# A change to a kernel

A Trainium2 kernel in raw Bass. Each change is traced through the code before it is run; then its result is given, and at the end why.

## The inputs

From the reference program:

~~~python
kernel_name = 'mk_gnn_ffn_d4_gnn_r8_e359c9'
~~~

The reference program's inputs, by name, type and shape:

~~~text
x: float32 [1250, 1024]
src: int32 [20000]
dst: int32 [20000]
edge_type_8: int32 [20000]
edge_weight: float32 [20000]
L0_gnn_rms_w: float32 [1024]
L0_gnn_W_down: float32 [1024, 256]
L0_gnn_Wl: float32 [256, 256]
L0_gnn_Wr: float32 [256, 256]
L0_gnn_att: float32 [4, 64]
L0_gnn_W_up: float32 [256, 1024]
L0_ffn_W_in: float32 [1024, 512]
L0_ffn_b_in: float32 [512]
L0_ffn_W_out: float32 [512, 1024]
L0_ffn_b_out: float32 [1024]
L1_gnn_weight: float32 [8, 1024, 1024]
L1_gnn_root: float32 [1024, 1024]
L1_gnn_bias: float32 [1024]
L1_gnn_w_gate: float32 [2048, 1024]
L1_gnn_b_gate: float32 [1024]
L1_ffn_ternary_weight: int32 [1024, 1024]
L1_ffn_bias: float32 [1024]
L1_ffn_act_scale: float32 []
L2_gnn_W: float32 [1024, 1024]
L2_gnn_a: float32 [1, 2048]
L2_ffn_clip_x: float32 [1]
L2_ffn_clip_down: float32 [1]
L2_ffn_w_gate: float32 [352, 1024]
L2_ffn_w_up: float32 [352, 1024]
L2_ffn_w_down: float32 [1024, 352]
L3_gnn_wenc: float32 [500, 1024]
L3_gnn_benc: float32 [500]
L3_gnn_wdec: float32 [1024, 500]
L3_gnn_bdec: float32 [1024]
L3_gnn_conv_weight: float32 [500, 500]
L3_gnn_lin_weight: float32 [500, 500]
L3_ffn_w1: float32 [8, 1024, 512]
L3_ffn_b1: float32 [8, 512]
L3_ffn_w2: float32 [8, 512, 1024]
L3_ffn_b2: float32 [8, 1024]
L3_ffn_wr: float32 [1024, 8]
L3_ffn_br: float32 [8]
~~~

## The kernel

This version passes the check below. Parts that the changes do not touch are left out, as marked.

~~~python
from contextlib import ExitStack
import concourse.bass as bass
from concourse import mybir
F32 = mybir.dt.float32
BF16 = mybir.dt.bfloat16
I32 = mybir.dt.int32
ALU = mybir.AluOpType
ACT = mybir.ActivationFunctionType
AX = mybir.AxisListType
RMAX = bass.bass_isa.ReduceOp.max
N = 1250
R = 125
T = N // R
D = 1024
KC = D // 128
# ... lines 16 to 18 left out
LANES = 4
NT = -(-((E + T * (SLOT - 1)) // SLOT) // LANES) * LANES
NR = 8
COLS = [(0, 417), (417, 834), (834, 1250)]
ROUND = 12582912.0
FLOOR = 0.5 - 1.0 / 256
FAR = 1.0e30
ds = bass.ds
SRC, DST, YROW, CROW, LOC, WGT, TYP, REC = 0, 1, 2, 3, 4, 5, 6, 8
def semaphore(nc, st, name, pool_dma=False):
# ... lines 29 to 36 left out
def lanes(nc, st, name, n=2, pool_dma=False):
    return [semaphore(nc, st, f"{name}{u}", pool_dma) for u in range(n)]
def steps(eng, n, body, after=0):
    first = isinstance(after, int) and after == 0
    if first:
        body(0)
    with eng.Fori(1 if first else 0, n) as i:
        body(i)
def unless_first(eng, sem, value):
    if not (isinstance(value, int) and value == 0):
        eng.wait_ge(sem, value)
# ... lines 48 to 53 left out
            def _(sp):
                for dst, src in edge_inputs:
                    sp.dma_start(dst, src).then_inc(K.edges_in, 16)
                sp.dma_start(K.X[:, :, :], K.x_dram.rearrange("(t p) d -> p t d", p=R)).then_inc(K.x_in, 16)
                sp.wait_ge(K.x_in, 16)
            @block.vector
            def _(dve):
                dve.memset(K.ones[:, :], 1.0).then_inc(ones_set, 1)
                dve.wait_ge(consts_set, 3)
                dve.tensor_copy(K.identb[:, :], K.ident[:, :])
                for h in range(4):
                    dve.tensor_copy(K.ident4b[:, h, :], K.ident[:, :])
            @block.gpsimd
            def _(pool):
                pool.wait_ge(ones_set, 1)
                pool.affine_select(out=K.ident[:, :], in_=K.ones[:, :], compare_op=ALU.is_equal, fill=0.0,
                                   base=0, pattern=[[-1, 128]], channel_multiplier=1).then_inc(consts_set, 1)
                pool.affine_select(out=K.upper[:, :], in_=K.ones[:, :], compare_op=ALU.is_gt, fill=0.0,
                                   base=0, pattern=[[1, 128]], channel_multiplier=-1).then_inc(consts_set, 1)
                pool.iota(K.count[:, :], pattern=[[1, NT]], base=0, channel_multiplier=0,
                          allow_small_or_imprecise_dtypes=True).then_inc(consts_set, 1)
def sort_edges(nc, K, key, records, tile_node, table, name):
    with ExitStack() as st:
        sb = lambda n, s, d=F32: st.enter_context(nc.sbuf_tensor(f"{name}_{n}", s, d))
        sem = lambda n: semaphore(nc, st, f"{name}_{n}")
        key_f = sb("key_f", [R, EP])
        group = sb("group", [R, EP])
# ... lines 81 to 90 left out
        blank = sb("blank", [SLOT, NT, REC], I32)
        ps = st.enter_context(nc.psum_tensor(f"{name}_ps", [128, 2, 512], F32))
        totals_set, ranks_ready, pos_ready = sem("totals_set"), sem("ranks_ready"), sem("pos_ready")
        blank_set, table_blank, loaded, sending = sem("blank_set"), sem("table_blank"), sem("loaded"), sem("sending")
# ... lines 95 to 98 left out
        with nc.Block() as block:
# ... lines 100 to 177 left out
                def step(i):
                    for u in range(LANES):
                        unless_first(dve, lane_sent[u], i * 16)
                        dve.tensor_copy(lane[:, u, :], pay[:, ds(i * LANES + u, 1), :].rearrange("p a c -> p (a c)")
                                        ).then_inc(lane_full[u], 1)
                steps(dve, EP // LANES, step)
            @block.tensor
            def _(pe):
                pe.wait_ge(totals_set, 1)
                pe.matmul(ps[0:R, 0, 0:T], K.upper[0:R, 0:R], total[:, :], start=True, stop=True)
                pe.matmul(ps[:, 1, 0:T], K.ones[0:R, :], total[:, :], start=True, stop=True).then_inc(ranks_ready, 1)
            @block.gpsimd
            def _(pool):
                pool.wait_ge(table_blank, 16)
                with pool.Fori(0, EP // LANES) as i:
                    for u in range(LANES):
                        pool.wait_ge(lane_full[u], i + 1)
                        pool.sem_inc(sending, 1)
# ... lines 196 to 198 left out
            def _(sp):
                sp.wait_ge(blank_set, 1)
# ... lines 201 to 262 left out
def divide_rows(dve, x, mean, rstd, sd_high, sd_low, work, out, turned, i):
# ... lines 264 to 268 left out
    unless_first(dve, turned, i)
    dve.scalar_tensor_tensor(out=out, in0=q, scalar=4097.0, in1=q, op0=ALU.mult, op1=ALU.subtract)
    dve.drain()
    dve.scalar_tensor_tensor(out=high, in0=q, scalar=4097.0, in1=out, op0=ALU.mult, op1=ALU.subtract)
    dve.drain()
    dve.tensor_tensor(out, q, high, ALU.subtract)
    for half, part in ((sd_high, high), (sd_high, out), (sd_low, high), (sd_low, out)):
        dve.drain()
# ... lines 277 to 283 stand in the diff
        stats = sb("stats", [R, T, 2, 6])
        mv = sb("mv", [R, T, 2])
        var = sb("var", [R, T])
        sd = sb("sd", [R, T])
        rows = sb("rows", [R, 2, D])
        rms_sd, root = sb("rms_sd", [R, T]), sb("root", [R, T])
        temps, top, most = sb("temps", [R, 6, T]), sb("top", [R, 2, T]), sb("most", [128, 1])
        topped = sem("topped")
        if precise:
            sums, work = sb("sums", [R, 32]), sb("work", [R, 3, D])
            sd_high, sd_low = sb("sd_high", [R, T]), sb("sd_low", [R, T])
        rms_w = sb("rms_w", [128, KC])
# ... lines 296 to 302 stand in the diff
                if rms is not None:
                    with nc.allow_non_contiguous_dma(reason="one column per chunk"):
                        sp.dma_start(rms_w[:, :], rms.rearrange("(c p) -> p c", p=128)).then_inc(rms_in, 16)
                for dst, src, s in prefetch:
# ... lines 307 to 312 stand in the diff
                with dve.Fori(0, T) as t:
                    x = K.X[:, ds(t, 1), :].rearrange("p a d -> p (a d)")
                    for h in range(2):
                        dve.bn_stats(stats[:, ds(t, 1), h, :].rearrange("p a d -> p (a d)"), x[:, 512 * h:512 * (h + 1)])
# ... lines 317 to 320 left out
                if precise:
                    for t in range(T):
                        row = K.X[:, t, :]
# ... lines 324 to 346 left out
                if magnitude is not None:
# ... lines 348 to 358 left out
                    dve.tensor_reduce(most[0:R, :], top[:, 1, :], AX.X, ALU.max).then_inc(topped, 1)
# ... lines 360 to 380 left out
                def step(i):
                    for u in range(2):
                        t = ds(i * 2 + u, 1)
                        x = K.X[:, t, :].rearrange("p a d -> p (a d)")
                        if precise:
                            divide_rows(dve, x, K.mean[:, t], K.rstd[:, t], sd_high[:, t], sd_low[:, t], work, rows[:, u, :],
# ... lines 387 to 392 stand in the diff
            if magnitude is not None:
                @block.gpsimd
                def _(pool):
                    pool.wait_ge(topped, 1)
                    pool.partition_all_reduce(magnitude[:, :], most[:, :], 128, RMAX)
            @block.tensor
            def _(pe):
                def step(i):
                    for u in range(2):
                        unless_first(pe, emptied[u], i)
                        pe.wait_ge(rows_full[u], i + 1)
                        for k in range(KC):
                            last = pe.transpose(ps[u][:, k // 4, (k % 4) * R:(k % 4 + 1) * R],
                                                rows[:, u, 128 * k:128 * (k + 1)], K.ident[0:R, 0:R])
                        last.then_inc(turned[u], 1)
                steps(pe, T // 2, step)
            @block.scalar
            def _(act):
# ... lines 411 to 416 left out
                with act.Fori(0, T // 2) as i:
                    for u in range(2):
                        act.wait_ge(turned[u], i + 1)
                        if rms is None:
                            for h in range(2):
                                last = act.activation(XT[:, 4 * h:4 * h + 4, ds((i * 2 + u) * R, R)],
                                                      ps[u][:, h, 0:4 * R].rearrange("p (c r) -> p c r", c=4), ACT.Copy)
                        else:
                            for k in range(KC):
                                last = act.activation(XT[:, k, ds((i * 2 + u) * R, R)],
                                                      ps[u][:, k // 4, (k % 4) * R:(k % 4 + 1) * R], ACT.Copy,
                                                      scale=rms_w[:, k:k + 1])
                        last.then_inc(emptied[u], 1)
def rows_product(nc, name, lhs, weights, width, consume, loaded=(), out_width=0, tables=(), fetch=None, prefetch=()):
    with ExitStack() as st:
        sb = lambda n, s, d=F32: st.enter_context(nc.sbuf_tensor(f"{name}_{n}", s, d))
        kp = [a.shape[0] for a in lhs]
        left = [sb(f"left{n}", [a.shape[0], 2, a.shape[1], R], a.dtype) for n, a in enumerate(lhs)]
        banks = -(-width // 512)
        ps = [st.enter_context(nc.psum_tensor(f"{name}_ps{u}", [R, 512 * banks], F32)) for u in range(2)]
        out = sb("out", [R, 2, out_width]) if tables else None
        rows_in = sb("rows_in", [R, 2, fetch.shape[1]]) if fetch is not None else None
        fetched = lanes(nc, st, f"{name}_fetched")
        left_full, multiplied, consumed, stored = (lanes(nc, st, f"{name}_{n}")
                                                   for n in ("left_full", "multiplied", "consumed", "stored"))
        with nc.Block() as block:
            @block.scalar
            def _(act):
                def step(i):
                    for u in range(2):
                        unless_first(act, multiplied[u], i)
                        for n, a in enumerate(lhs):
                            last = act.activation(left[n][:, u, :, :], a[:, :, ds((i * 2 + u) * R, R)], ACT.Copy)
                        last.then_inc(left_full[u], 1)
                steps(act, T // 2, step)
            @block.tensor
            def _(pe):
                for s, v in loaded:
                    pe.wait_ge(s, v)
                def step(i):
                    for u in range(2):
                        unless_first(pe, consumed[u], i)
                        pe.wait_ge(left_full[u], i + 1)
                        for b in range(banks):
                            cols = slice(512 * b, min(width, 512 * (b + 1)))
                            todo = [(n, k) for n, a in enumerate(lhs) for k in range(a.shape[1])]
                            for n, k in todo:
                                last = pe.matmul(ps[u][:, cols], left[n][:, u, k, :], weights[n][:, k, cols],
                                                 start=(n, k) == todo[0], stop=(n, k) == todo[-1])
                        last.then_inc(multiplied[u], 1)
                steps(pe, T // 2, step)
            @block.vector
            def _(dve):
                def step(i):
                    for u in range(2):
# ... lines 472 to 474 left out
                        if fetch is not None:
                            dve.wait_ge(fetched[u], (i + 1) * 16)
                        dve.wait_ge(multiplied[u], i + 1)
                        consume(dve, i * 2 + u, u, ps[u], out, rows_in).then_inc(consumed[u], 1)
                steps(dve, T // 2, step)
            @block.sync
            def _(sp):
# ... lines 482 to 485 left out
                if fetch is not None:
                    for u in range(2):
                        sp.dma_start(rows_in[:, u, :], fetch[u * R:(u + 1) * R, :]).then_inc(fetched[u], 16)
                if tables:
                    with sp.Fori(0, T // 2) as i:
                        for u in range(2):
                            sp.wait_ge(consumed[u], i + 1)
# ... lines 493 to 504 left out
        ps = [st.enter_context(nc.psum_tensor(f"{name}_ps{u}", [128, 512], F32)) for u in range(4)]
        multiplied, finished = sem("multiplied"), sem("finished")
        parts = [(m, c) for m in range(n_chunks) for c in cols]
# ... lines 508 to 521 left out
            def _(act):
                for j, (m, (c0, c1)) in enumerate(parts):
                    act.wait_ge(multiplied, j + 1)
                    finish(act, m, c0, c1, ps[j % 4][0:chunk, 0:c1 - c0]).then_inc(finished, 1)
            @block.sync
            def _(sp):
                for dst, src, s in prefetch:
                    sp.dma_start(dst, src).then_inc(s, 16)
def turn_matrices(nc, K, name, jobs, loaded=()):
# ... lines 531 to 533 left out
        ps = [st.enter_context(nc.psum_tensor(f"{name}_ps{u}", [128, 512], dt)) for u in range(4)]
        turned, copied = sem("turned"), sem("copied")
        parts = [(src, dst, cp, c, b) for src, dst, cp in jobs for c in range(src.shape[2] // cp)
                 for b in range(0, src.shape[1], 4)]
        ident = K.ident if dt == F32 else K.identb
# ... lines 539 to 552 left out
            def _(dve):
                for j, (src, dst, cp, c, b) in enumerate(parts):
                    rp, nb = src.shape[0], min(4, src.shape[1] - b)
                    dve.wait_ge(turned, j + 1)
                    dve.tensor_copy(dst[:, c, b * rp:(b + nb) * rp], ps[j % 4][0:cp, 0:nb * rp]).then_inc(copied, 1)
# ... lines 558 to 562 left out
        index = st.enter_context(nc.sbuf_tensor(f"{name}_index", [SLOT, LANES, 4], I32))
        banks = -(-width // 512)
        ps = [st.enter_context(nc.psum_tensor(f"{name}_ps{u}", [R, 512 * banks], F32)) for u in range(2)]
        fetching, indexed = sem("fetching"), lanes(nc, st, f"{name}_indexed", LANES)
        gathered = lanes(nc, st, f"{name}_gathered", LANES, pool_dma=True)
        prepared, middled, built, multiplied = (lanes(nc, st, f"{name}_{n}", LANES) for n in
                                                ("prepared", "middled", "built", "multiplied"))
        absorbed = lanes(nc, st, f"{name}_absorbed")
        STEPS = NT // LANES
# ... lines 572 to 604 left out
                def take(i, u):
                    b = dve.value_load(tile_node[0:1, ds(i * LANES + u, 1)], min_val=0, max_val=T - 1)
                    dve.drain()
                    dve.wait_ge(multiplied[u], i + 1)
                    absorb(dve, b, ps[u % 2]).then_inc(absorbed[u % 2], 1)
# ... lines 610 to 627 left out
                def _(act):
                    with act.Fori(0, STEPS) as i:
                        for u in range(LANES):
                            act.wait_ge(prepared[u], i + 1)
                            middle(act, i * LANES + u, u).then_inc(middled[u], 1)
            @block.tensor
            def _(pe):
                def step(i):
                    for u in range(LANES):
                        unless_first(pe, absorbed[u % 2], i * 2 + u // 2)
                        pe.wait_ge(built[u], i + 1)
                        pe.wait_ge(gathered[u], (i + 1) * (16 * n_cols))
                        products(pe, u, ps[u % 2]).then_inc(multiplied[u], 1)
                steps(pe, STEPS, step)
def turn_rows(nc, K, name, produce, cp, chunks, dst):
    with ExitStack() as st:
        rows = st.enter_context(nc.sbuf_tensor(f"{name}_rows", [R, 2, cp * chunks], F32))
        ps = [st.enter_context(nc.psum_tensor(f"{name}_ps{u}", [128, 2, 512], F32)) for u in range(2)]
        rows_full, turned, emptied = (lanes(nc, st, f"{name}_{n}") for n in ("rows_full", "turned", "emptied"))
        with nc.Block() as block:
            @block.vector
            def _(dve):
                def step(i):
                    for u in range(2):
                        unless_first(dve, turned[u], i)
                        produce(dve, i * 2 + u, rows[:, u, :]).then_inc(rows_full[u], 1)
                steps(dve, T // 2, step)
# ... lines 655 to 683 left out
            def _(dve):
                dve.memset(part[:, :], 0.0)
                dve.drain()
                dve.tensor_reduce(part[0:p, :], src.rearrange("p c n -> p (c n)"), AX.X, ALU.max,
                                  apply_absolute_value=True).then_inc(reduced, 1)
            @block.gpsimd
            def _(pool):
                pool.wait_ge(reduced, 1)
                pool.partition_all_reduce(out[:, :], part[:, :], 128, RMAX).then_inc(shared, 1)
def quantize(nc, K, name, src, scale, whole, low=None, limits=None):
# ... lines 694 to 718 left out
def on_vector(nc, body, name="v"):
    with nc.Block() as block:
        @block.vector
        def _(dve):
            body(dve)
def on_scalar(nc, body):
    with nc.Block() as block:
        @block.scalar
        def _(act):
            body(act)
# ... lines 729 to 733 left out
            def _(sp):
                for dst, src in moves:
                    sp.dma_start(dst, src).then_inc(moved, 16)
                sp.wait_ge(moved, 16 * len(moves))
# ... lines 738 to 742 left out
def flat(ap):
    return ap.rearrange("p a d -> p (a d)")
def quantize_rows(dve, src, amax, work, inverse, floor=None, temps=None):
    C = src.shape[1]
    dve.tensor_reduce(amax, src, AX.X, ALU.max, apply_absolute_value=True)
# ... lines 748 to 765 left out
    HID, H = 256, 4
    HD = HID // H
    with ExitStack() as st:
        sb = lambda n, s, d=F32: st.enter_context(nc.sbuf_tensor(f"l0_{n}", s, d))
        sem = lambda n: semaphore(nc, st, f"l0_{n}")
        weights_in = sem("weights_in")
# ... lines 772 to 958 left out
        index = st.enter_context(nc.sbuf_tensor(f"{name}_index", [SLOT, LANES, 4], I32))
        rows = st.enter_context(nc.sbuf_tensor(f"{name}_rows", [SLOT, LANES, w], F32))
        gathered = lanes(nc, st, f"{name}_gathered", LANES, pool_dma=True)
        indexed, kept = (lanes(nc, st, f"{name}_{n}", LANES) for n in ("indexed", "kept"))
        fetching = semaphore(nc, st, f"{name}_fetching")
# ... lines 964 to 978 left out
            def _(dve):
                with dve.Fori(0, NT // LANES) as i:
                    for u in range(LANES):
                        dve.wait_ge(gathered[u], (i + 1) * 16)
                        dve.tensor_copy(flat(dst[:, ds(i * LANES + u, 1), :]), rows[:, u, :]).then_inc(kept[u], 1)
def quantized_ffn(nc, K, I):
    F = 512
    with ExitStack() as st:
        sb = lambda n, s, d=F32: st.enter_context(nc.sbuf_tensor(f"f0_{n}", s, d))
        weights_in = semaphore(nc, st, "f0_weights_in")
# ... lines 989 to 994 left out
        hT = sb("hT", [128, 4, N])
# ... lines 996 to 1034 left out
                def _(pool):
                    pool.wait_ge(reduced, 1)
                    pool.partition_all_reduce(col_max[:, :], part[:, :], 128, RMAX).then_inc(shared, 1)
                @block.tensor
                def _(pe):
                    pe.wait_ge(quantized, 1)
                    for m in range(4):
                        last = pe.matmul(ps[:, m:m + 1], col_max[0:1, 128 * m:128 * (m + 1)], K.ones[0:1, 0:1],
                                         start=True, stop=True)
                    last.then_inc(quantized, 1)
# ... lines 1045 to 1095 left out
                    def store(r, v):
                        with sp.Fori(0, H) as i:
                            for u in range(2):
                                sp.wait_ge(copied[u], (r * 2 + v) * H + i + 1)
                                sp.wait_ge(K.edges_in, 64)
                                sp.dma_start(Y[ds((r * 2 + v) * N + (i * 2 + u) * R, R), :], out[:, u, :]
                                             ).then_inc(stored[u], 16)
# ... lines 1103 to 1120 left out
                        def step(i):
                            for u in range(2):
                                unless_first(act, multiplied[u], r * H + i)
                                act.activation(left[:, u, :, :], XT[:, :, ds((i * 2 + u) * R, R)], ACT.Copy
                                               ).then_inc(left_full[u], 1)
# ... lines 1126 to 1149 left out
                        def step(i):
                            for u in range(2):
                                unless_first(dve, stored[u], (r * H + i) * 16)
                                dve.wait_ge(multiplied[u], r * H + i + 1)
                                dve.tensor_copy(out[:, u, :], ps[u][:, :]).then_inc(copied[u], 1)
# ... lines 1155 to 1157 left out
        bias = st.enter_context(nc.sbuf_tensor("l1_bias", [R, D], F32))
# ... lines 1159 to 1205 left out
        sb = lambda n, s, d=F32: st.enter_context(nc.sbuf_tensor(f"f1_{n}", s, d))
        weights_in = semaphore(nc, st, "f1_weights_in")
        wT = sb("wT", [128, KC, D], BF16)
        bias = sb("bias", [R, D])
# ... lines 1210 to 1237 left out
        sb = lambda n, s, d=F32: st.enter_context(nc.sbuf_tensor(f"l2_{n}", s, d))
        weights_in = semaphore(nc, st, "l2_weights_in")
# ... lines 1240 to 1304 left out
def gated_ffn(nc, K, I):
    F, FP = 352, 88
    FC = F // FP
    with ExitStack() as st:
        sb = lambda n, s, d=F32: st.enter_context(nc.sbuf_tensor(f"f2_{n}", s, d))
        weights_in = semaphore(nc, st, "f2_weights_in")
# ... lines 1311 to 1317 left out
        gate, up = sb("gate", [FP, FC, N]), sb("up", [FP, FC, N])
# ... lines 1319 to 1349 left out
        with ExitStack() as s2:
            sb2 = lambda n, s, d=F32: s2.enter_context(nc.sbuf_tensor(f"f2_{n}", s, d))
# ... lines 1352 to 1368 left out
        with nc.sbuf_tensor("f2_y", [R, D], F32) as y:
# ... lines 1370 to 1376 left out
def convolution_layer(nc, K, I):
    M, MP, MC = 500, 125, 4
    with ExitStack() as st:
        sb = lambda n, s, d=F32: st.enter_context(nc.sbuf_tensor(f"l3_{n}", s, d))
# ... lines 1381 to 1385 left out
        with ExitStack() as s2:
            sb2 = lambda n, s, d=F32: s2.enter_context(nc.sbuf_tensor(f"l3_{n}", s, d))
            hT = sb2("hT", [MP, MC, N])
            with ExitStack() as s3:
                sb3 = lambda n, s, d=F32: s3.enter_context(nc.sbuf_tensor(f"l3_{n}", s, d))
# ... lines 1391 to 1405 left out
                XT = sb3("XT", [128, KC, N])
                normalize(nc, K, XT, "l3_norm")
                columns_product(nc, "l3_enc", [XT[:, :, :]], [w_encT[:, :, :]], MP, MC,
                                lambda act, m, c0, c1, p: act.activation(hT[:, m, c0:c1], p, ACT.Sigmoid,
                                                                         bias=b_enc[:, m:m + 1]))
# ... lines 1411 to 1415 left out
        with ExitStack() as s2:
            g = s2.enter_context(nc.sbuf_tensor("l3_g", [SLOT, LANES, M], F32))
            onehot = s2.enter_context(nc.sbuf_tensor("l3_onehot", [SLOT, LANES, R], F32))
# ... lines 1419 to 1429 left out
        turn_rows(nc, K, "l3_turnh", lambda dve, t, rows: dve.tensor_copy(rows, flat(hout[:, ds(t, 1), :])), MP, MC,
                  houtT[:, :, :])
        def decode(dve, t, u, product, out, rows):
            x = flat(K.X[:, ds(t, 1), :])
            dve.tensor_tensor(x, x, product[:, 0:D], ALU.add)
            dve.drain()
            return dve.tensor_tensor(x, x, b_dec[:, :], ALU.add)
# ... lines 1437 to 1457 stand in the diff
            wide = lambda a: a.unsqueeze(2).broadcast_to([R, T, NE])
            def choose(dve):
                dve.tensor_reduce(one[:, :], logit[:, :, :], AX.X, ALU.max)
                dve.drain()
                dve.tensor_tensor(logit[:, :, :], logit[:, :, :], wide(one[:, :]), ALU.subtract)
                dve.drain()
                dve.tensor_scalar(gate[:, :, :], logit[:, :, :], 0.0, None, ALU.is_equal)
                dve.memset(one[:, :], 0.0)
                dve.drain()
                for e in range(NE):
                    here = first[:, :, e:e + 1].rearrange("p t a -> p (t a)")
                    mark = gate[:, :, e:e + 1].rearrange("p t a -> p (t a)")
                    dve.tensor_tensor(here, mark, one[:, :], ALU.is_gt)
                    dve.drain()
                    dve.tensor_tensor(one[:, :], one[:, :], here, ALU.max)
                    dve.drain()
# ... lines 1474 to 1575 stand in the diff
    ctx = ExitStack()
    with ctx:
        sb = lambda n, s, d=F32: ctx.enter_context(nc.sbuf_tensor(n, s, d))
        sem = lambda n: semaphore(nc, ctx, n)
        K = Shared()
        K.scratch = lambda n, s, d=F32: nc.dram_tensor(n, s, d, kind="Internal").ap()
        K.x_dram = I["x"]
        K.act_scale = I["L1_ffn_act_scale"]
        K.X = sb("X", [R, T, D])
        K.mean, K.rstd = sb("mean", [R, T]), sb("rstd", [R, T])
        K.ones, K.ident, K.upper = sb("ones", [128, 128]), sb("ident", [128, 128]), sb("upper", [128, 128])
        K.identb, K.ident4b = sb("identb", [128, 128], BF16), sb("ident4b", [128, 4, 128], BF16)
        K.count, K.round = sb("count", [128, NT]), sb("round", [128, 1])
        K.by_dst, K.by_src = sb("by_dst", [SLOT, NT, REC], I32), sb("by_src", [SLOT, NT, REC], I32)
        K.dst_tile, K.src_tile = sb("dst_tile", [1, NT], I32), sb("src_tile", [1, NT], I32)
        K.edges_in, K.x_in = sem("edges_in"), sem("x_in")
        K.inv_count = K.scratch("inv_count", [N * NR, 1])
        with ExitStack() as st:
            sb2 = lambda n, s, d=F32: st.enter_context(nc.sbuf_tensor(n, s, d))
# ... lines 1595 to 1631 left out
~~~

## The check

Each version is built for the chip and then run in the instruction-level simulator with its race detector on. The run must end, and the outputs must be finite and agree with the reference within bounds. A version can fail by a data race, a semaphore race, a deadlock, NaN or inf, wrong values, a read of memory that it has not written, or a refusal by the build. The simulator fills memory that was never written with NaN and refuses most reads of bytes that still belong to an earlier tile. The race detector takes semaphore waits and drains, with what follows from them, as order. Queue order serves between TensorE's matmuls and transposes, except in the row-tile case below; on another engine it does not order a compute instruction's write after an earlier compute instruction's read, whatever the distance. It also counts as data races, when nothing orders them, two engines on one PSUM bank and 32-partition quadrant, reads included; two matmuls from different row tiles of one tiling mode into one bank and quadrant; and two Pool instructions in which different Q7 cores both read or both write the same 16 partitions, the cores being counted from each operand's start partition. A wait on an engine's compute instruction covers its earlier compute instructions. Most reads of SBUF or PSUM bytes last written under another tensor's name are refused, padding included.

## Change 1, to the kernel above

~~~diff
--- before.py
+++ after.py
@@ -277,7 +277,7 @@
         dve.scalar_tensor_tensor(out=rest, in0=part, scalar=half, in1=rest, op0=ALU.mult, op1=ALU.add)
     dve.drain()
     return dve.scalar_tensor_tensor(out=out, in0=rest, scalar=rstd, in1=q, op0=ALU.mult, op1=ALU.add)
-def normalize(nc, K, XT, name, rms=None, prefetch=(), magnitude=None, precise=False):
+def normalize(nc, K, XT, name, rms=None, prefetch=(), magnitude=None, precise=False, table=None):
     with ExitStack() as st:
         sb = lambda n, s, d=F32: st.enter_context(nc.sbuf_tensor(f"{name}_{n}", s, d))
         sem = lambda n: semaphore(nc, st, f"{name}_{n}")
@@ -296,7 +296,8 @@
         ps = [st.enter_context(nc.psum_tensor(f"{name}_ps{u}", [128, 2, 512], F32)) for u in range(2)]
         var_ready, sd_ready = sem("var_ready"), sem("sd_ready")
         rms_var, rms_in = sem("rms_var"), sem("rms_in")
-        rows_full, turned, emptied = (lanes(nc, st, f"{name}_{n}") for n in ("rows_full", "turned", "emptied"))
+        rows_full, turned, emptied, stored = (lanes(nc, st, f"{name}_{n}")
+                                              for n in ("rows_full", "turned", "emptied", "stored"))
         with nc.Block() as block:
             @block.sync
             def _(sp):
@@ -307,6 +308,13 @@
                     sp.dma_start(dst, src).then_inc(s, 16)
                 if rms is not None:
                     sp.wait_ge(rms_in, 16)
+                if table is not None:
+                    with sp.Fori(0, T // 2) as i:
+                        for u in range(2):
+                            sp.wait_ge(rows_full[u], i + 1)
+                            sp.dma_start(table[ds((i * 2 + u) * R, R), :], rows[:, u, :]).then_inc(stored[u], 16)
+                    for u in range(2):
+                        sp.wait_ge(stored[u], 16 * (T // 2))
             @block.vector
             def _(dve):
                 dve.wait_ge(K.x_in, 16)
@@ -387,6 +395,8 @@
                                         turned[u], i).then_inc(rows_full[u], 1)
                             continue
                         unless_first(dve, turned[u], i)
+                        if table is not None:
+                            unless_first(dve, stored[u], i * 16)
                         dve.tensor_scalar(rows[:, u, :], x, K.mean[:, t], scale[:, t],
                                           ALU.subtract, ALU.mult).then_inc(rows_full[u], 1)
                 steps(dve, T // 2, step)
@@ -1437,21 +1447,29 @@
         rows_product(nc, "l3_dec", [houtT[:, :, :]], [w_decT[:, :, :]], D, decode)
 def expert_ffn(nc, K, I):
     NE, F, FC = 8, 512, 4
+    ROWS = 2 * R
+    GROUPS = -(-((N + NE * (ROWS - 1)) // ROWS) // 2) * 2
+    S = 2 * GROUPS
     with ExitStack() as st:
         sb = lambda n, s, d=F32: st.enter_context(nc.sbuf_tensor(f"f3_{n}", s, d))
-        XT = sb("XT", [128, KC, N])
-        w1, w2 = sb("w1", [128, 2, KC, F]), sb("w2", [128, 2, FC, D])
-        b1, b2 = sb("b1", [128, 2, FC]), sb("b2", [R, 2, D])
-        wr, br = sb("wr", [128, KC, NE]), sb("br", [R, NE])
-        weights_in = semaphore(nc, st, "f3_weights_in")
-        gate = sb("gate", [R, T, NE])
-        with nc.allow_non_contiguous_dma(reason="the router's rows are short"):
-            normalize(nc, K, XT, "f3_norm", prefetch=[
-                (wr[:, :, :], I["L3_ffn_wr"].rearrange("(c p) n -> p c n", p=128), weights_in),
-                (br[:, :], I["L3_ffn_br"].unsqueeze(0).broadcast_to([R, NE]), weights_in)])
+        normed = K.scratch("f3_normed", [N, D])
+        order = K.scratch("f3_order", [S * R, 1], I32)
+        results = K.scratch("f3_results", [S * R, D])
+        place = sb("place", [R, T], I32)
+        share = sb("share", [R, T])
+        ids = sb("ids", [R, S], I32)
+        expert = sb("expert", [1, GROUPS], I32)
         with ExitStack() as s2:
             sb2 = lambda n, s, d=F32: s2.enter_context(nc.sbuf_tensor(f"f3_{n}", s, d))
-            logit, first, one, two = sb2("logit", [R, T, NE]), sb2("first", [R, T, NE]), sb2("one", [R, T]), sb2("two", [R, T])
+            XT = sb2("XT", [128, KC, N])
+            wr, br = sb2("wr", [128, KC, NE]), sb2("br", [R, NE])
+            gate = sb2("gate", [R, T, NE])
+            weights_in = semaphore(nc, s2, "f3_weights_in")
+            with nc.allow_non_contiguous_dma(reason="the router's rows are short"):
+                normalize(nc, K, XT, "f3_norm", table=normed, prefetch=[
+                    (wr[:, :, :], I["L3_ffn_wr"].rearrange("(c p) n -> p c n", p=128), weights_in),
+                    (br[:, :], I["L3_ffn_br"].unsqueeze(0).broadcast_to([R, NE]), weights_in)])
+            logit, first, one = sb2("logit", [R, T, NE]), sb2("first", [R, T, NE]), sb2("one", [R, T])
             def keep(dve, t, u, product, out, rows):
                 return dve.tensor_tensor(flat(logit[:, ds(t, 1), :]), product[:, 0:NE], br[:, :], ALU.add)
             rows_product(nc, "f3_route", [XT[:, :, :]], [wr[:, :, :]], NE, keep, loaded=[(weights_in, 32)])
@@ -1474,102 +1492,249 @@
                 dve.scalar_tensor_tensor(out=logit[:, :, :], in0=first[:, :, :], scalar=-FAR, in1=logit[:, :, :],
                                          op0=ALU.mult, op1=ALU.add)
                 dve.drain()
-                dve.tensor_reduce(two[:, :], logit[:, :, :], AX.X, ALU.max)
-            def weigh(dve):
-                dve.tensor_scalar(two[:, :], two[:, :], 1.0, None, ALU.add)
-                dve.drain()
-                dve.reciprocal(two[:, :], two[:, :])
-                dve.drain()
-                dve.tensor_tensor(gate[:, :, :], first[:, :, :], wide(two[:, :]), ALU.mult)
+                dve.tensor_reduce(share[:, :], logit[:, :, :], AX.X, ALU.max)
             on_vector(nc, choose)
-            on_scalar(nc, lambda act: act.activation(two[:, :], two[:, :], ACT.Exp))
-            on_vector(nc, weigh)
-        hT = sb("hT", [128, FC, N])
-        left = sb("left", [128, 2, FC, R])
-        y = sb("y", [R, D])
-        upper = [st.enter_context(nc.psum_tensor(f"f3_up{u}", [128, 512], F32)) for u in range(4)]
+            before, counted = sb2("before", [128, T + 1, NE]), sb2("counted", [128, 5, NE])
+            at, node = sb2("at", [R, T, NE]), sb2("node", [R, T], I32)
+            node_f, place_f = sb2("node_f", [R, T]), sb2("place_f", [R, T])
+            group_f, blank = sb2("group_f", [1, GROUPS]), sb2("blank", [1, S * R], I32)
+            ps = s2.enter_context(nc.psum_tensor("f3_ps", [128, 2, 512], F32))
+            exp_done, ranked, blank_set, blank_in, numbered, placed = (
+                semaphore(nc, s2, f"f3_{n}") for n in ("exp_done", "ranked", "blank_set", "blank_in", "numbered", "placed"))
+            sent, ids_in = semaphore(nc, s2, "f3_sent", pool_dma=True), semaphore(nc, s2, "f3_ids_in")
+            with nc.Block() as block:
+                @block.scalar
+                def _(act):
+                    act.activation(share[:, :], share[:, :], ACT.Exp).then_inc(exp_done, 1)
+                @block.tensor
+                def _(pe):
+                    marks = first[:, :, :].rearrange("p t e -> p (t e)")
+                    pe.matmul(ps[0:R, 0, 0:T * NE], K.upper[0:R, 0:R], marks, start=True, stop=True)
+                    pe.matmul(ps[:, 1, 0:T * NE], K.ones[0:R, :], marks, start=True, stop=True).then_inc(ranked, 1)
+                @block.vector
+                def _(dve):
+                    dve.memset(blank[:, :], 0).then_inc(blank_set, 1)
+                    dve.memset(before[:, 0, :], 0.0)
+                    dve.memset(counted[:, 4, :], 1.0)
+                    dve.wait_ge(exp_done, 1)
+                    dve.tensor_scalar(share[:, :], share[:, :], 1.0, None, ALU.add)
+                    dve.drain()
+                    dve.reciprocal(share[:, :], share[:, :])
+                    dve.wait_ge(ranked, 1)
+                    for t in range(T):
+                        dve.tensor_tensor(before[:, t + 1, :], before[:, t, :], ps[:, 1, t * NE:(t + 1) * NE], ALU.add)
+                        dve.drain()
+                    dve.tensor_scalar(counted[:, 0, :], before[:, T, :], ROWS - 1.0, 1.0 / ROWS, ALU.add, ALU.mult)
+                    dve.drain()
+                    dve.tensor_scalar(counted[:, 0, :], counted[:, 0, :], -(0.5 - 0.5 / ROWS), ROUND, ALU.add, ALU.add)
+                    dve.drain()
+                    dve.tensor_scalar(counted[:, 0, :], counted[:, 0, :], ROUND, None, ALU.subtract)
+                    dve.drain()
+                    dve.tensor_tensor_scan(counted[:, 1, :], counted[:, 4, :], counted[:, 0, :], 0.0, ALU.mult, ALU.add)
+                    dve.drain()
+                    dve.tensor_tensor(counted[:, 2, :], counted[:, 1, :], counted[:, 0, :], ALU.subtract)
+                    dve.tensor_tensor(at[:, :, :], before[0:R, 0:T, :],
+                                      ps[0:R, 0, 0:T * NE].rearrange("p (t e) -> p t e", t=T), ALU.add)
+                    dve.drain()
+                    dve.scalar_tensor_tensor(out=at[:, :, :], in0=counted[0:R, 2, :].unsqueeze(1).broadcast_to([R, T, NE]),
+                                             scalar=float(ROWS), in1=at[:, :, :], op0=ALU.mult, op1=ALU.add)
+                    dve.drain()
+                    dve.tensor_tensor(at[:, :, :], at[:, :, :], first[:, :, :], ALU.mult)
+                    dve.drain()
+                    dve.tensor_reduce(place_f[:, :], at[:, :, :], AX.X, ALU.add)
+                    dve.memset(group_f[:, :], 0.0)
+                    dve.wait_ge(numbered, 1)
+                    dve.tensor_copy(node[:, :], node_f[:, :])
+                    dve.drain()
+                    dve.tensor_copy(place[:, :], place_f[:, :]).then_inc(placed, 1)
+                    for e in range(NE):
+                        dve.scalar_tensor_tensor(out=group_f[:, :], in0=K.count[0:1, 0:GROUPS], scalar=counted[0:1, 1, e:e + 1],
+                                                 in1=group_f[:, :], op0=ALU.is_ge, op1=ALU.add)
+                        dve.drain()
+                    dve.tensor_scalar(expert[:, :], group_f[:, :], NE - 1.0, None, ALU.min)
+                @block.gpsimd
+                def _(pool):
+                    pool.iota(node_f[:, :], pattern=[[R, T]], base=0, channel_multiplier=1,
+                              allow_small_or_imprecise_dtypes=True).then_inc(numbered, 1)
+                    pool.wait_ge(blank_in, 16)
+                    pool.wait_ge(placed, 1)
+                    for t in range(T):
+                        pool.indirect_dma_start(order[:, :], bass.IndirectOffsetOnAxis(ap=place[:, t:t + 1], axis=0),
+                                                node[:, t:t + 1], None).then_inc(sent, 16)
+                        pool.wait_ge(sent, 16 * (t + 1))
+                @block.sync
+                def _(sp):
+                    sp.wait_ge(blank_set, 1)
+                    sp.dma_start(order.rearrange("s a -> a s"), blank[:, :]).then_inc(blank_in, 16)
+                    sp.wait_ge(blank_in, 16)
+                    sp.wait_ge(sent, 16 * T)
+                    with nc.allow_non_contiguous_dma(reason="one number per row"):
+                        sp.dma_start(ids[:, :], order.rearrange("(s p) a -> p (s a)", p=R)).then_inc(ids_in, 16)
+                    sp.wait_ge(ids_in, 16)
+        experts(nc, K, I, S, normed, ids, expert, results)
+        with ExitStack() as s2:
+            index = s2.enter_context(nc.sbuf_tensor("f3_back_index", [R, 2, 1], I32))
+            rows = s2.enter_context(nc.sbuf_tensor("f3_back_rows", [R, 2, D], F32))
+            indexed, added = lanes(nc, s2, "f3_back_indexed"), lanes(nc, s2, "f3_added")
+            fetched = lanes(nc, s2, "f3_back_fetched", pool_dma=True)
+            fetching = semaphore(nc, s2, "f3_back_fetching")
+            with nc.Block() as block:
+                @block.gpsimd
+                def _(pool):
+                    def step(i):
+                        for u in range(2):
+                            unless_first(pool, added[u], i)
+                            pool.tensor_copy(index[:, u, :], place[:, ds(i * 2 + u, 1)]).then_inc(indexed[u], 1)
+                            pool.wait_ge(indexed[u], i + 1)
+                            pool.sem_inc(fetching, 1)
+                            pool.indirect_dma_start(rows[:, u, :], None, results,
+                                                    bass.IndirectOffsetOnAxis(ap=index[:, u, :], axis=0)
+                                                    ).then_inc(fetched[u], 16)
+                    steps(pool, T // 2, step)
+                @block.vector
+                def _(dve):
+                    with dve.Fori(0, T // 2) as i:
+                        for u in range(2):
+                            x = flat(K.X[:, ds(i * 2 + u, 1), :])
+                            dve.wait_ge(fetched[u], (i + 1) * 16)
+                            dve.scalar_tensor_tensor(out=x, in0=rows[:, u, :], scalar=share[:, ds(i * 2 + u, 1)], in1=x,
+                                                     op0=ALU.mult, op1=ALU.add).then_inc(added[u], 1)
+def experts(nc, K, I, S, normed, ids, expert, results):
+    F, FC = 512, 4
+    with ExitStack() as st:
+        sb = lambda n, s, d=F32: st.enter_context(nc.sbuf_tensor(f"f3_{n}", s, d))
+        w1, w2 = sb("w1", [128, 2, KC, F]), sb("w2", [128, 2, FC, D])
+        b1, b2 = sb("b1", [128, 2, FC]), sb("b2", [R, 2, D])
+        index, rows = sb("index", [R, LANES, 1], I32), sb("rows", [R, LANES, D])
+        xT, hT = sb("xT", [128, 2, KC, 2 * R]), sb("hT", [128, 2, FC, 2 * R])
+        y = sb("y", [R, 2, D])
+        turn = st.enter_context(nc.psum_tensor("f3_turn", [128, 2, 512], F32))
+        upper = st.enter_context(nc.psum_tensor("f3_up", [128, 2, 512], F32))
         lower = [st.enter_context(nc.psum_tensor(f"f3_down{u}", [R, D], F32)) for u in range(2)]
-        w_in, w_used = lanes(nc, st, "f3_w_in"), lanes(nc, st, "f3_w_used")
-        up_done, up_taken = (semaphore(nc, st, f"f3_{n}") for n in ("up_done", "up_taken"))
-        left_full, multiplied, consumed = (lanes(nc, st, f"f3_{n}") for n in ("left_full", "multiplied", "consumed"))
-        parts = [(m, c) for m in range(FC) for c in COLS]
-        P, H = len(parts), T // 2
+        w1_in, w2_in, w_used = (lanes(nc, st, f"f3_{n}") for n in ("w1_in", "w2_in", "w_used"))
+        indexed, turned = (lanes(nc, st, f"f3_{n}", LANES) for n in ("indexed", "turned"))
+        fetched, fetching = lanes(nc, st, "f3_fetched", LANES, pool_dma=True), semaphore(nc, st, "f3_fetching")
+        emptied, up_done, gelu_done, x_full = (semaphore(nc, st, f"f3_{n}") for n in
+                                               ("emptied", "up_done", "gelu_done", "x_full"))
+        h_used, multiplied, consumed, stored = (lanes(nc, st, f"f3_{n}") for n in
+                                                ("h_used", "multiplied", "consumed", "stored"))
+        STEPS = S // LANES
         with nc.Block() as block:
+            @block.gpsimd
+            def _(pool):
+                def step(i):
+                    for u in range(LANES):
+                        unless_first(pool, turned[u], i)
+                        pool.tensor_copy(index[:, u, :], ids[:, ds(i * LANES + u, 1)]).then_inc(indexed[u], 1)
+                        pool.wait_ge(indexed[u], i + 1)
+                        pool.sem_inc(fetching, 1)
+                        pool.indirect_dma_start(rows[:, u, :], None, normed,
+                                                bass.IndirectOffsetOnAxis(ap=index[:, u, :], axis=0)
+                                                ).then_inc(fetched[u], 16)
+                steps(pool, STEPS, step)
             @block.sync
             def _(sp):
-                def load(e, v):
+                def load(group, v):
+                    e = sp.value_load(expert[0:1, ds(group, 1)], min_val=0, max_val=7)
                     one = lambda a: a[ds(e, 1)]
                     with nc.allow_non_contiguous_dma(reason="a column of biases per chunk"):
-                        sp.dma_start(w1[:, v, :, :], one(I["L3_ffn_w1"]).rearrange("a (c p) n -> p (a c) n", p=128)).then_inc(w_in[v], 16)
-                        sp.dma_start(w2[:, v, :, :], one(I["L3_ffn_w2"]).rearrange("a (c p) n -> p (a c) n", p=128)).then_inc(w_in[v], 16)
-                        sp.dma_start(b1[:, v, :], one(I["L3_ffn_b1"]).rearrange("a (c p) -> p (a c)", p=128)).then_inc(w_in[v], 16)
-                        sp.dma_start(b2[:, v, :], one(I["L3_ffn_b2"]).broadcast_to([R, D])).then_inc(w_in[v], 16)
-                load(0, 0)
-                load(1, 1)
-                with sp.Fori(0, NE // 2 - 1) as i:
+                        sp.dma_start(w1[:, v, :, :], one(I["L3_ffn_w1"]).rearrange("a (c p) n -> p (a c) n", p=128)).then_inc(w1_in[v], 16)
+                        sp.dma_start(b1[:, v, :], one(I["L3_ffn_b1"]).rearrange("a (c p) -> p (a c)", p=128)).then_inc(w1_in[v], 16)
+                        sp.dma_start(w2[:, v, :, :], one(I["L3_ffn_w2"]).rearrange("a (c p) n -> p (a c) n", p=128)).then_inc(w2_in[v], 16)
+                        sp.dma_start(b2[:, v, :], one(I["L3_ffn_b2"]).broadcast_to([R, D])).then_inc(w2_in[v], 16)
+                def store(i, v):
+                    for h in range(2):
+                        sp.wait_ge(consumed[h], i * 2 + (v + 1))
+                        sp.nop()
+                        sp.dma_start(results[ds((i * 4 + v * 2 + h) * R, R), :], y[:, h, :]).then_inc(stored[h], 16)
+                for v in range(2):
+                    load(v, v)
+                with sp.Fori(0, STEPS - 1) as i:
                     for v in range(2):
+                        store(i, v)
                         sp.wait_ge(w_used[v], i + 1)
-                        sp.wait_ge(weights_in, 32)
                         load(i * 2 + 2 + v, v)
+                for v in range(2):
+                    store(STEPS - 1, v)
+                for h in range(2):
+                    sp.wait_ge(stored[h], 16 * 2 * STEPS)
             @block.tensor
             def _(pe):
-                def pair(i):
+                def transposes(i, v):
+                    for h in range(2):
+                        unless_first(pe, emptied, i * 4 + (2 * v + h))
+                        pe.wait_ge(fetched[2 * v + h], (i + 1) * 16)
+                        for k in range(KC):
+                            last = pe.transpose(turn[:, k // 4, (k % 4) * R:(k % 4 + 1) * R],
+                                                rows[:, 2 * v + h, 128 * k:128 * (k + 1)], K.ident[0:R, 0:R])
+                        last.then_inc(turned[2 * v + h], 1)
+                def group(i, v, last_group):
+                    pe.wait_ge(w1_in[v], (i + 1) * 32)
+                    pe.wait_ge(x_full, i * 4 + (2 * v + 2))
+                    for m in range(FC):
+                        for k in range(KC):
+                            last = pe.matmul(upper[:, m // 2, (m % 2) * 256:(m % 2) * 256 + 2 * R],
+                                             w1[:, v, k, 128 * m:128 * (m + 1)], xT[:, v, k, :],
+                                             start=(k == 0), stop=(k == KC - 1))
+                        last.then_inc(up_done, 1)
+                    if not last_group:
+                        transposes(i + v, 1 - v)
+                    pe.wait_ge(w2_in[v], (i + 1) * 32)
+                    pe.wait_ge(gelu_done, i * 8 + (4 * v + 4))
+                    for h in range(2):
+                        unless_first(pe, consumed[h], i * 2 + v)
+                        for b in range(2):
+                            for k in range(FC):
+                                last = pe.matmul(lower[h][:, 512 * b:512 * (b + 1)], hT[:, v, k, h * R:(h + 1) * R],
+                                                 w2[:, v, k, 512 * b:512 * (b + 1)], start=(k == 0), stop=(k == FC - 1))
+                        last.then_inc(multiplied[h], 1)
+                    pe.nop().then_inc(h_used[v], 1)
+                transposes(0, 0)
+                for v in range(2):
+                    group(0, v, False)
+                with pe.Fori(1, STEPS - 1) as i:
                     for v in range(2):
-                        e = i * 2 + v
-                        pe.wait_ge(w_in[v], (i + 1) * 64)
-                        for j, (m, (c0, c1)) in enumerate(parts):
-                            if j >= 4:
-                                pe.wait_ge(up_taken, e * P + (j - 3))
-                            else:
-                                unless_first(pe, up_taken, e * P)
-                            for k in range(KC):
-                                last = pe.matmul(upper[j % 4][:, 0:c1 - c0], w1[:, v, k, 128 * m:128 * (m + 1)], XT[:, k, c0:c1],
-                                                 start=(k == 0), stop=(k == KC - 1))
-                            last.then_inc(up_done, 1)
-                        def tile(t):
-                            for u in range(2):
-                                unless_first(pe, consumed[u], e * H + t)
-                                pe.wait_ge(left_full[u], e * H + t + 1)
-                                for b in range(2):
-                                    for k in range(FC):
-                                        last = pe.matmul(lower[u][:, 512 * b:512 * (b + 1)], left[:, u, k, :],
-                                                         w2[:, v, k, 512 * b:512 * (b + 1)], start=(k == 0), stop=(k == FC - 1))
-                                last.then_inc(multiplied[u], 1)
-                        steps(pe, H, tile, after=e)
-                steps(pe, NE // 2, pair)
+                        group(i, v, False)
+                for v in range(2):
+                    group(STEPS - 1, v, v == 1)
             @block.scalar
             def _(act):
-                def pair(i):
+                def take(i, v):
+                    for h in range(2):
+                        act.wait_ge(turned[2 * v + h], i + 1)
+                        for q in range(2):
+                            last = act.activation(xT[:, v, 4 * q:4 * q + 4, h * R:(h + 1) * R],
+                                                  turn[:, q, 0:4 * R].rearrange("p (c r) -> p c r", c=4), ACT.Copy)
+                        last.then_inc(emptied, 1)
+                        act.drain()
+                        act.nop().then_inc(x_full, 1)
+                def group(i, v, last_group):
+                    unless_first(act, h_used[v], i)
+                    for m in range(FC):
+                        act.wait_ge(up_done, i * 8 + (4 * v + m + 1))
+                        act.activation(hT[:, v, m, :], upper[:, m // 2, (m % 2) * 256:(m % 2) * 256 + 2 * R], ACT.Gelu,
+                                       bias=b1[:, v, m:m + 1]).then_inc(gelu_done, 1)
+                    if not last_group:
+                        take(i + v, 1 - v)
+                take(0, 0)
+                for v in range(2):
+                    group(0, v, False)
+                with act.Fori(1, STEPS - 1) as i:
                     for v in range(2):
-                        e = i * 2 + v
-                        for j, (m, (c0, c1)) in enumerate(parts):
-                            act.wait_ge(up_done, e * P + (j + 1))
-                            act.activation(hT[:, m, c0:c1], upper[j % 4][:, 0:c1 - c0], ACT.Gelu, bias=b1[:, v, m:m + 1]
-                                           ).then_inc(up_taken, 1)
-                        act.drain()
-                        def tile(t):
-                            for u in range(2):
-                                unless_first(act, multiplied[u], e * H + t)
-                                act.activation(left[:, u, :, :], hT[:, :, ds((t * 2 + u) * R, R)], ACT.Copy).then_inc(left_full[u], 1)
-                        steps(act, H, tile, after=e)
-                steps(act, NE // 2, pair)
+                        group(i, v, False)
+                for v in range(2):
+                    group(STEPS - 1, v, v == 1)
             @block.vector
             def _(dve):
-                with dve.Fori(0, NE // 2) as i:
+                def step(i):
                     for v in range(2):
-                        e = i * 2 + v
-                        with dve.Fori(0, H) as t:
-                            for u in range(2):
-                                tile = t * 2 + u
-                                x = flat(K.X[:, ds(tile, 1), :])
-                                g = gate[:, ds(tile, 1), ds(e, 1)].rearrange("p a b -> p (a b)")
-                                dve.drain()
-                                dve.wait_ge(multiplied[u], e * H + t + 1)
-                                dve.tensor_tensor(y[:, :], lower[u][:, :], b2[:, v, :], ALU.add)
-                                dve.drain()
-                                dve.scalar_tensor_tensor(out=x, in0=y[:, :], scalar=g, in1=x, op0=ALU.mult,
-                                                         op1=ALU.add).then_inc(consumed[u], 1)
+                        for h in range(2):
+                            unless_first(dve, stored[h], (i * 2 + v) * 16)
+                            dve.wait_ge(multiplied[h], i * 2 + (v + 1))
+                            dve.tensor_tensor(y[:, h, :], lower[h][:, :], b2[:, v, :], ALU.add).then_inc(consumed[h], 1)
+                        dve.drain()
                         dve.nop().then_inc(w_used[v], 1)
+                steps(dve, STEPS, step)
 class Shared:
     pass
 def gnn_ffn_stack(nc, I, out):
~~~

### Trace

1. Hunks in order.
   - `normalize` gains `table=None`.
   - A semaphore pair `stored` is made beside `rows_full`, `turned` and `emptied`.
   - SP stores `rows[:, u, :]` to `table`, raising `stored[u]` by 16, and waits for the end counts.
   - Vector waits on `stored[u]` before rewriting `rows`.
   - `expert_ffn` gets `ROWS`, `GROUPS`, `S`, DRAM scratches `f3_normed`, `f3_order`, `f3_results`, and tiles `place`, `share`, `ids`, `expert`. `XT`, `wr`, `br` and `gate` move into an inner scope.
   - A ranking block replaces `weigh`: PSUM `f3_ps` (2 banks), scatters into `order`, a load of `ids`.
   - New `experts`: PSUM `turn` (2 banks), `upper` (2 banks), `lower` (2 × 2 banks), with new weight, gather, transpose and store loops on all engines.
   - A gather of `results` adds into `K.X`. The dense loops over all experts go, with their `up_taken`, `left_full` and `w_in`.

2. Table store. Vector on trip i of lane u waits `turned[u]` ≥ i and `stored[u]` ≥ 16i, then writes. SP waits `rows_full[u]` ≥ i+1 and stores. At i=0 neither wait is made; at i=1 both cover trip 0; at i=4 `stored` must be 64, which four stores give. The end wait is 16·5 = 80, five stores. One store per lane is in flight, so the count cannot be met by another. Closed. The DMA writes `normed` rows 0 to 1249, all of them.

3. Sizes. GROUPS: (1250 + 8·249)//250 = 3242//250 = 12, already even; S = 24, STEPS = 6, S·R = 3000. The sum of ceil(n_e/250) cannot exceed 12, so no place is past 2999. PSUM in `experts`: 2 + 2 + 4 = 8 banks, exactly the memory. SBUF bytes per partition in `experts`: 32768 + 32768 + 32 + 8192 + 16 + 16384 + 16000 + 8000 + 8192, about 122 KB. The removed set (`XT` 40000, weights 65536, `b2` 8192, `hT` 20000, `left` 4000, `y` 4096) was about 142 KB, so space does not grow there.

4. Ranking block. PE writes bank 0 then bank 1 of `ps`, and raises `ranked` on the last matmul; Vector reads both only after `dve.wait_ge(ranked, 1)`. No bank is shared in time. ACT's Exp is followed by `exp_done`, on which Vector waits. Is `node` complete when Pool scatters? Vector drains between `node` and `place`, and `placed` is raised on `place`; Pool waits for it. Is `order` blank first? Pool waits `blank_in` ≥ 16. Each scatter is waited for with `16 * (t + 1)`, and SP loads `ids` after 160. `counted` rows 0, 1, 2 and 4 are each written and drained before their reads. Unplaced slots hold 0, a legal row. Closed.

5. Gather lanes in `experts`. Pool at trip i waits `turned[u]` ≥ i, copies the index, waits its own `indexed`, then gathers. PE waits `fetched` ≥ 16(i+1) before transposing lane u. `turned` thus follows the earlier gather, so rewriting `index` and `rows` is safe.

6. `turn` banks. PE's transposes at (i, v, h) wait `emptied` ≥ 4i + 2v + h: first 0 (skipped), then 1, 2, 3, 4. ACT waits `turned` and reads both banks, raising `emptied` on the second copy. Can PE write `turn` while ACT reads it? The wait on the full running count forbids it. Closed by `unless_first(pe, emptied, i * 4 + (2 * v + h))`. `x_full` follows `act.drain()`, so `xT` is whole at 2, 4, 6.

7. `upper` banks. The write is `upper[:, m // 2, (m % 2) * 256:(m % 2) * 256 + 2 * R]`. The tile is [128, 2, 512] fp32, one 2 KiB bank per middle index. m=0 is columns 0–249 of bank 0, m=1 columns 256–505 of bank 0; m=2 and m=3 the same in bank 1.
   - PE for i=0, v=0: after m=0's eight matmuls, `last.then_inc(up_done, 1)` gives 1. Next, with no wait, m=1's eight matmuls write bank 0, all 128 partitions.
   - ACT: for m=0, `act.wait_ge(up_done, i * 8 + (4 * v + m + 1))` is `up_done` ≥ 1, then Gelu reads `upper[:, 0, 0:250]`, bank 0, all four quadrants.
   
   Does anything hold PE's m=1 until that Gelu is done? The only PE wait on `gelu_done` is `pe.wait_ge(gelu_done, i * 8 + (4 * v + 4))`, after the m loop. Does anything hold ACT until m=1 is done? It waits for 1, and m=1 gives 2. So the Gelu of m=0 and the matmuls of m=1 are unordered on one bank and one quadrant set. Disjoint columns do not help: the Trainium skill's PSUM page states that two engines on one bank × quadrant collide at any address and calls for semaphores by bank. The removed code gave each part its own tile, `upper[j % 4]`, one bank each. The same repeats for m=2 against m=3 in bank 1, and in every group.

8. Accumulation in the shared bank. m=1's `start=True` clears bank 0's bits, but m=0's group has ended and its data stay, so values are not lost by that.

9. Across groups, the next group's m=0 comes after PE's wait for `gelu_done` ≥ 4 of this group, so only the within-group pairs are open.

10. `hT` and `h_used`. `pe.nop().then_inc(h_used[v], 1)` is no completion signal, as the skill says of a trailing nop. Does ACT then overwrite `hT[:, v]` too early? Its Gelu in the next trip also waits `up_done` from a matmul issued after those reads, and matmuls complete in program order. Closed by that wait. Rewriting `xT[:, 1 - v]` closes the same way: ACT has waited on `up_done` of a later group than the reader.

11. `lower`, weights, `y`. PE waits `consumed[h]` ≥ 2i + v before rewriting `lower[h]`; Vector waits `multiplied[h]`. The weights reload after `w_used[v]`, raised behind a drain that follows both adds; the adds follow PE's lower matmuls, which follow the Gelus reading `b1`. Vector waits `stored[h]` ≥ 16(2i + v), and SP's store waits `consumed`. Last end wait 16·12 = 192, twelve stores per h. No cycle: on trip 0 both weight pairs are loaded before any store is awaited.

12. Return. Pool's gather waits `added[u]`, Vector waits `fetched[u]`; each lane has one gather in flight. `results` rows in use were all stored before the block ended.

13. Weighing: the arithmetic, counts and space hold. The certain fault is step 7: a TensorE write of `upper` for m=1 with a ScalarE read for m=0 in one bank and its quadrants, ordered by nothing, in the first group. No earlier fault was found. The forecast is a data race by PSUM bank conflict.

Verdict before the run: it fails with a data race (chance of passing: 4 in 100).

### Result

The version failed with a data race.

~~~text
PsumBankConflict: PSUM bank conflict (core 0): Activation READ(f3_up) and the earlier PE WRITE(f3_up) both use PSUM bank 2, partitions 0-31, and nothing orders them: the earlier instruction is PE instruction #5642 and engine Activation is only synchronized with PE instructions through #5634.
Prior Instruction I-12518 :  PE Matmult out=[dt.float32@f3_up_set+256:[[1024, 128], [1, 250]]] in=[dt.float32@f3_xT_set+1750:[[4000, 128], [1, 250]], dt.float32@f3_w1_set+3712:[[8192, 128], [1, 128]]] start_tensor_calc=False stop_tensor_calc=True tile_size=(128, 128) tile_position=(0, 0)  update:S[f3_up_done]++1
Current Instruction I-12981 : ACT Activation wait:S[f3_up_done]>=1 out=[dt.float32@f3_hT_set:[[2000, 128], [1, 250]]] in=[dt.float32@f3_up_set:[[1024, 128], [1, 250]], dt.float32@f3_b1_set:[[8, 128], [1, 1]], 1, 0] func=ActivationFunctionType.Gelu  update:S[f3_gelu_done]++1
~~~

## Trying a fix

Step 7 found this fault. The PE write at `f3_up_set+256`, #5642, ends m=1's eight matmuls; Activation's Gelu at `f3_up_set`, waiting `f3_up_done` ≥ 1, knows PE only through #5634, m=0's last. Each Gelu must wait for both parts of its bank.

~~~diff
--- before.py
+++ after.py
@@ -1712,5 +1712,5 @@
                     unless_first(act, h_used[v], i)
                     for m in range(FC):
-                        act.wait_ge(up_done, i * 8 + (4 * v + m + 1))
+                        act.wait_ge(up_done, i * 8 + (4 * v + (m // 2) * 2 + 2))
                         act.activation(hT[:, v, m, :], upper[:, m // 2, (m % 2) * 256:(m % 2) * 256 + 2 * R], ACT.Gelu,
                                        bias=b1[:, v, m:m + 1]).then_inc(gelu_done, 1)
~~~

The Gelus now wait for 2, 2, 4, 4 within a group, so both writes of a bank precede its reads. PE fills bank 1 while ACT reads bank 0, and the next group's writes follow `gelu_done` ≥ 4. PE waits for no Gelu inside the m loop, so no cycle arises, and no space is added. The remaining risk is a later fault in the loops, such as the stores or the return gather, that the first stop hid. Chance of passing: 86 in 100.

The patched version passed the check.

The run confirms that no race or later fault remains in the simulator; the patched version was not run on a chip. The patch cures the fault: only the waits for m=0 and m=2 grow, from 1 and 3 to 2 and 4. It gives up the overlap of m=0's Gelu with m=1's matmuls, and likewise for m=2 and m=3. A `gelu_done` wait on PE before each odd m would be another place.

## Why change 1 failed

The rule, in the Trainium skill's PSUM page and in the check's terms, is that two engines need order by bank × quadrant, not by address. Before the change, each part had its own tile, `upper[j % 4]`, one bank each, and PE waited on `up_taken` before reusing one. A chip would be harmed where the accesses overlap: the page reports `PSUM_COLLISION`, status 1004 and wrong data for readers.

The trace in hindsight. The forecast was right, and step 7 decided it. Step 9 holds too: the wait for all four Gelus guards the next group's writes, which is why mending the order within a group was enough.

Step 11's "Last end wait 16·12 = 192, twelve stores per h" agrees with the code: `sp.wait_ge(stored[h], 16 * 2 * STEPS)` with STEPS = 6 is 192.

The patched version settles the later steps for the simulator only.

To carry over. When a change packs two matmul outputs into one PSUM bank, check that every read of that bank by another engine is ordered against every matmul into the same quadrants. The read may wait for the matmul or the matmul for the read, but disjoint columns give no protection within the same quadrants.
